# A change to a kernel

A Trainium2 kernel in raw Bass. Each change is traced through the code before it is run; then its result is given, and at the end why.

## The inputs

From the reference program:

~~~python
kernel_name = 'mk_adaln_d1_jaxref_r4_91c680'
~~~

The reference program's inputs, by name, type and shape:

~~~text
L0_attn_x: float32 [16, 512, 256]
L0_attn_Wq: float32 [512, 256]
L0_attn_Wkv_down: float32 [64, 256]
L0_attn_Wk_up: float32 [512, 64]
L0_attn_Wv_up: float32 [512, 64]
L0_attn_Wo: float32 [256, 512]
L0_ffn_Wr: float32 [256, 8]
L0_ffn_br: float32 [8]
L0_ffn_W1: float32 [8, 256, 1024]
L0_ffn_b1: float32 [8, 1024]
L0_ffn_W2: float32 [8, 1024, 256]
L0_ffn_b2: float32 [8, 256]
L0_ffn_gamma: float32 [256]
L0_ffn_beta: float32 [256]
L0_ffn_token_mask: int32 [4, 512]
L0_c: float32 [16, 256]
L0_wmod: float32 [256, 1536]
~~~

## The kernel

This version passes the check below. Parts that the changes do not touch are left out, as marked.

~~~python
import math
# ... lines 2 to 8 stand in the diff
NB, T, D = 16, 512, 256
H, R = 8, 64
KC = D // P
TC = T // P
NT = NB * T
NCH = NT // P
E, F = 8, 1024
CAP = -(-NT * 5 // (E * 4))
BLK = 256
SPARES = BLK
EPS = 1e-5
# ... lines 20 to 26 stand in the diff
class Stream:
    def __init__(self, sem, per, step, base):
        self.sem, self.per, self.step, self.base = sem, per, step, base
    def done(self, ins):
        ins.then_inc(self.sem, self.step)
    def wait(self, eng, b, k):
        value = b * (self.per * self.step) + (k + 1) * self.step + self.base
        if not isinstance(value, int) or value > self.base:
            eng.wait_ge(self.sem, value)
def start(eng, streams):
    for stream in streams:
        if stream.base:
            eng.sem_inc(stream.sem, stream.base)
# ... lines 40 to 43 left out
        self.sem, self.parity = sem, parity
    def done(self, ins):
        ins.then_inc(self.sem, 16)
    def wait(self, eng, b):
        eng.wait_ge(self.sem, b * 8 + (16 - 8 * self.parity))
class Chain:
    def __init__(self, eng, sem):
        self.eng, self.sem, self.n = eng, sem, 0
# ... lines 52 to 59 left out
def build_program(nc, ap, out):
    top = ExitStack()
    with top:
        def sb(name, shape, dt=F32, ctx=top):
            return ctx.enter_context(nc.sbuf_tensor(name, shape, dt))
        def sem(name, ctx=top):
            return ctx.enter_context(nc.semaphore(name))
        PS = top.enter_context(nc.psum_tensor("PS", [P, 8, 512], F32))
        h2_dram = nc.dram_tensor("h2_rows", [NT + SPARES, D + E], F32).ap()
        acc_dram = nc.dram_tensor("acc_rows", [NT + SPARES, D], F32).ap()
        mod_dram = nc.dram_tensor("mod_rows", [NB, 5, D], F32).ap()
        m = dict(PS=PS, h2_dram=h2_dram, acc_dram=acc_dram, mod_dram=mod_dram)
        m["X1"] = sb("X1", [P, NCH, D])
        m["IDENT"] = sb("IDENT", [P, P])
        m["LOGITS"] = sb("LOGITS", [P, NCH, E])
        m["SAME"], m["LOWER"] = sb("SAME", [P, P]), sb("LOWER", [P, P])
        for k, shape in (("RANK8", [P, E]), ("IOT", [P, P]), ("SPARE", [P, E * CAP // P]), ("TOK1", [P, 2, NCH]), ("ECOL", [P, 1]),
                         ("PIDX", [P, 1]), ("LOW8", [P, 1]), ("NEED", [P, BASE - 1]), ("NBLEV", [P, NBLV]),
                         ("LEVEL", [P, NDIG, BASE]), ("STEP", [P, NDIG, BASE]), ("MOVE", [P, NDIG, BASE])):
            m[k] = sb(k, shape)
        with ExitStack() as attn:
            def sba(name, shape, dt=F32):
                return sb(name, shape, dt, attn)
            for k, shape, dt in (
# ... lines 84 to 88 left out
                    ("SA", [P, KC, NB], F32), ("CA1", [P, KC, NB], F32),
                    ("K2", [P, 2, T], F32R), ("Q2", [P, H, T], F32R),
# ... lines 91 to 94 left out
        m["GBG"], m["s_gbg"] = sb("GBG", [P, NB, D]), sem("tgbg")
        m["INFO"], m["GATEp"] = sb("INFO", [1, 3 * E + 2], I32), sb("GATEp", [P, 7])
        m["s_w1"], m["s_w2"], m["s_b"] = Stream(sem("fw1"), 1, 16, 0), Stream(sem("fw2"), 1, 16, 0), sem("fb")
        with nc.Block() as block:
            with ExitStack() as kept:
                def sbk(name, shape, dt=F32):
                    return sb(name, shape, dt, kept)
                m["IDX"] = sbk("IDX", [P, E * CAP // P], U32)
# ... lines 103 to 111 left out
def attention(nc, ap, m, sem, sb):
    PS, IDENT, X1, LOGITS = m["PS"], m["IDENT"], m["X1"], m["LOGITS"]
    AH, AL, DH, DL, GH, GL, WR, BR = (m[k] for k in ("AH", "AL", "DH", "DL", "GH", "GL", "WR", "BR"))
    x_rows = ap["L0_attn_x"].rearrange("b (c p) n -> p (b c) n", p=P)
    NHI, NLO = sb("NHI", [P, KC, T], F32R), sb("NLO", [P, KC, T], F32R)
    MODB = sb("MODB", [P, 4, D])
    K1, K2 = sb("K1", [P, 2, T], F32R), m["K2"]
    V1, ONE = m["V1"], m["ONE"]
    Q1, Q2 = sb("Q1", [P, H, T], F32R), m["Q2"]
    NMAX, MROW = sb("NMAX", [P, 2, 2 * TC]), sb("MROW", [2 * TC, P], F32R)
    PF, SF = sb("PF", [P, 2 * TC, T]), sb("SF", [P, 2, 2, T])
    SPAN = (NB - 4) * TC * D
    def late(offset, *shape, rows=P):
        size = math.prod(shape)
        assert offset + size <= SPAN
        flat = X1[0:rows, 4 * TC:NCH, :].rearrange("p c n -> p (c n)")[:, offset:offset + size]
        if len(shape) == 2:
            return flat.rearrange("p (j n) -> p j n", j=shape[0])
        return flat
    WQ, WK, WD = late(0, H, D, rows=R), late(2048, H, R, rows=R), late(2560, D, rows=R)
    C, SG, ST = late(2816, D, rows=NB), late(3072, D, rows=NB), late(3328, KC, NB)
    DIFF, DIFM = late(3360, P).bitcast(I32), late(3488, P).bitcast(I32)
# ... lines 134 to 140 stand in the diff
    modt_ps = PS[:, 1, 0:4 * NB].rearrange("p (j b) -> p j b", j=4)
    wdt_ps = PS[:, 2, 0:KC * R].rearrange("p (k r) -> p k r", k=KC)
    def pair_ps(j):
        return PS[:, 3 * (j // 2), (j % 2) * D:(j % 2 + 1) * D]
    s_c, s_wmt, s_wa, s_wm, s_wo, s_gb, s_wr = (sem(x) for x in ("s_c", "s_wmt", "s_wa", "s_wm", "s_wo", "s_gb", "s_wr"))
    s_id, s_zero, s_const, s_keypad, s_pad, s_diff, s_mask = (sem(x) for x in ("s_id", "s_zero", "s_const", "s_keypad", "s_pad", "s_diff", "s_mask"))
# ... lines 147 to 151 left out
    XF, RDEN = sb("XF", [P, T]), sb("RDEN", [P, T // 32])
    XH, XL = sb("XH", [P, H // 2, T], F32R), sb("XL", [P, H // 2, T], F32R)
    XN1, H2 = sb("XN1", [P, TC, D]), sb("H2", [P, TC, D])
    LTF = sb("LTF", [P, T])
    YT = sb("YT", [P, 2, D])
    NF, H2T = sb("NF", [P, KC, T]), sb("H2T", [P, TC, KC, P])
# ... lines 158 to 162 left out
    def S(name, per, step=1, base=1):
        streams.append(Stream(sem(name), per, step, base))
# ... lines 165 to 180 left out
    s_mdma, m["s_h2out"] = S("mdma", H // 2, 16), S("h2out", 2, 16)
    s_h2out = m["s_h2out"]
    def st_bank(n):
        return PS[:, n % 2, :]
    def mx_bank(n):
        return PS[:, 2 + n % 2, :]
    def num_bank(p):
        return PS[:, 4 + p % 2, :]
# ... lines 189 to 218 left out
    def exists(b):
        return not isinstance(b, int) or 0 <= b < NB
    def job_bank(job):
        return PS[:, 6 + banks[job], :]
    def final(b):
        return isinstance(b, int) and b == NB - 1
    final_den, FINAL_PROJ = mx_bank(0), (0, 1, 3, 4)
    s_hmul2, s_hadd2 = sem("hmul2"), sem("hadd2")
    def proj_bank(b, job):
        return PS[:, FINAL_PROJ[job[1]], :] if final(b) else job_bank(job)
# ... lines 229 to 242 left out
    def batches(eng, body, first=3, looped=NB - 6):
# ... lines 244 to 249 left out
        for b in range(first + looped, NB + 2):
            body(b, b % 2)
    with nc.Block() as block:
        @block.sync
        def _(sp):
            def load_x(b, par, row):
                sp.dma_start(X1[:, bass.ds(row, TC), :], x_rows[:, bass.ds(row, TC), :]
                             ).then_inc(s_xin[par].sem, 16)
# ... lines 258 to 268 left out
            for j, name in enumerate(("L0_ffn_gamma", "L0_ffn_beta")):
                sp.dma_start(GB[:, j, :], ap[name].partition_broadcast(NB)).then_inc(s_gb, 16)
# ... lines 271 to 273 left out
            for row in range(NT, NT + SPARES, P):
                sp.dma_start(m["h2_dram"][row:row + P, :], ZERO).then_inc(s_out, 16)
                sp.dma_start(m["acc_dram"][row:row + P, :], ZERO[:, 0:D]).then_inc(s_out, 16)
            def body(b, par):
                if not (isinstance(b, int) and b == -2) and exists(b + 3):
                    row = snap(sp, (b + 3) * TC)
                    s_stat[0].wait(sp, b + 1, 2 * TC - 1)
                    load_x(b + 3, 1 - par, row)
                for n in range(UNITS):
# ... lines 283 to 297 left out
                    for _, pb in due((MOD_AT,), b, n):
                        row = snap(sp, pb)
                        s_gbb.wait(sp, pb - 1, TC - 1)
                        sp.dma_start(MODB[:, :, :], m["mod_dram"][bass.ds(row, 1), 0:4, :].rearrange("a j n -> (a j) n").partition_broadcast(P)
                                     ).then_inc(s_modin[(par - MOD_AT // UNITS) % 2].sem, 16)
            batches(sp, body)
        @block.gpsimd
        def _(pool):
            pool.memset(IDENT[:, :], 0.0).then_inc(s_id, 1)
            pool.wait_ge(s_id, 1)
            pool.affine_select(out=IDENT[:, :], in_=IDENT[:, :], compare_op=ALU.not_equal, fill=1.0, base=0,
                               pattern=[[-1, P]], channel_multiplier=1).then_inc(s_id, 1)
# ... lines 310 to 314 left out
            pool.iota(DIFF, pattern=[[1, P]], base=P, channel_multiplier=-1).then_inc(s_diff, 1)
# ... lines 316 to 318 left out
            def norm_scale(b):
# ... lines 320 to 322 left out
                cols, k, st = slice(0 if new else TC, 2 * TC if old else TC), scale_of(b), s_norm
                mean, var = MV[:, cols, 0], MV[:, cols, 1]
                v, y, t, nmr = (x[:, cols] for x in (NV, NY, NTMP, NB1))
                eps, half, one5, neg1 = (x[:, cols] for x in (EPSC, HALF, ONE5, NEG1))
# ... lines 327 to 363 left out
            def routing_constants():
                n = [0]
                def link(ins):
                    ins.then_inc(s_rc, 1)
                    n[0] += 1
                    pool.wait_ge(s_rc, n[0])
                f32 = dict(allow_small_or_imprecise_dtypes=True)
                RANK8, IOT, SPARE, TOK1, NEED, NBLEV = (m[x] for x in ("RANK8", "IOT", "SPARE", "TOK1", "NEED", "NBLEV"))
                LEVEL, STEP, MOVE = (m[x] for x in ("LEVEL", "STEP", "MOVE"))
                link(pool.iota(RANK8[:, :], pattern=[[-1, E]], base=E, channel_multiplier=0, **f32))
                link(pool.iota(ECOLI, pattern=[[0, 1]], base=0, channel_multiplier=1))
                link(pool.iota(m["PIDX"][:, :], pattern=[[0, 1]], base=0, channel_multiplier=1, **f32))
# ... lines 376 to 388 stand in the diff
                link(pool.tensor_tensor(COUNT, COUNT, SIGN, ALU.mult))
                link(pool.memset(MID2[:, :, 0:BY_DVE + 1], 0.0))
                for half in range(2):
                    link(pool.memset(MID2[:, half, BY_DVE + 1:], 0.5 * weight(NDIG // 2 * (half + 1) - 1)))
                link(pool.memset(NEED[:, 0:BY_DVE], float(CAP)))
                link(pool.memset(NEED[:, BY_DVE:], float(2 * CAP - NT)))
                for j, blocks in enumerate((0, 0, 2, 3, 4)):
                    link(pool.memset(NBLEV[:, j:j + 1], float(2 * blocks * BLK - NT)))
                for d in range(NDIG):
                    link(pool.tensor_scalar(STEP[:, d, :], SIGN, weight(d), None, ALU.mult))
                    link(pool.tensor_scalar(LEVEL[:, d, :], COUNT, weight(d), None, ALU.mult))
                for half in range(2):
                    rows = slice(NDIG // 2 * half, NDIG // 2 * (half + 1))
                    link(pool.tensor_tensor(LEVEL[:, rows, :], LEVEL[:, rows, :],
                                            MID2[:, half:half + 1, :].broadcast_to([P, NDIG // 2, BASE]), ALU.add))
# ... lines 404 to 407 left out
            def body(b, par):
                for n in range(UNITS):
# ... lines 410 to 420 left out
                    for job in [x for x in ORDER if x[0] == "n1t" and (at_slot(x) + LAG["n1t"]) % UNITS == n]:
                        idx, jb = job[1], b + job[2]
                        if exists(jb):
                            s_nhi.wait(pool, jb, idx)
                            s_q.wait(pool, jb - 1, 3)
                            s_nlo.done(pool.tensor_tensor(NLO[:, idx, :], NF[:, idx, :], NHI[:, idx, :].bitcast(F32),
                                                          ALU.subtract))
                    if n % 8 == (XH_AT + 1) % 8:
                        xb, p = unit(b, n - XH_AT - 1)
                        p = p // 8
                        if exists(xb) and not (final(xb) and p == H // 2 - 1):
                            s_xhi.wait(pool, xb, p)
                            s_proj.wait(pool, xb - 1, TC - 1)
                            s_xlo.done(pool.tensor_tensor(XL[:, p, :], XF[:, :], XH[:, p, :].bitcast(F32), ALU.subtract))
# ... lines 435 to 448 left out
            s_xn2.wait(pool, NB - 1, TC - 1)
            for c in range(TC):
                add_beta(NB - 1, c)
        @block.scalar
        def _(act):
# ... lines 454 to 456 left out
            for j in range(2):
                act.activation(DH[:, :, j * R:(j + 1) * R], wdt_ps, ACT.Copy).then_inc(s_aset, 1)
            act.activation(C[:, 0:1], C[:, 1:2], ACT.Exp)
            def body(b, par):
                for n in range(UNITS):
                    at = (b, n) if isinstance(b, int) else None
                    if at == (-1, 8):
                        act.wait_ge(s_pset, A_DONE)
                        for k in range(KC):
                            act.activation(AH[:, k, :], PS[:, 4 + k, :], ACT.Copy, scale=float(R) ** -0.5).then_inc(s_aset, 1)
                        act.wait_ge(s_dset, SA_DONE)
                    if at == (-1, 12):
                        act.wait_ge(s_pset, WOT_T)
                        for j in range(2):
                            act.activation(WOT[:, 2 * j:2 * j + 2, :], PS[:, 3 * j, :].rearrange("p (j n) -> p j n", j=2),
                                           ACT.Copy).then_inc(s_aset, 1)
                    if at == (-1, 13):
                        act.wait_ge(s_pset, G_DONE)
                        for j in range(2):
                            act.activation(GH[:, 2 * j:2 * j + 2, :], PS[:, 3 * j, :].rearrange("p (j n) -> p j n", j=2),
                                           ACT.Copy).then_inc(s_aset, 1)
                    if at == (-1, 26):
                        act.wait_ge(s_pset, MODS)
                        for j, raw in ((0, PS[0:NB, 1, 0:D]), (2, PS[0:NB, 1, D:2 * D]), (1, PS[0:NB, 0, 0:D]), (4, PS[0:NB, 0, D:2 * D])):
                            act.activation(MR[:, j, :], raw, ACT.Copy).then_inc(s_aset, 1)
# ... lines 482 to 486 left out
                    for job, odds in [(job, odds) for job in ORDER for odds, lag in ACTS.get(job[0], ()) if (at_slot(job) + lag) % UNITS == n]:
# ... lines 488 to 493 left out
                        jp = (par + off) % 2
                        if kind == "mrow":
                            s_mt.wait(act, jb, idx)
                            s_mdma.wait(act, jb, idx - 1)
                            s_mrow.done(act.activation(MROW[:, :], bank[0:2 * TC, 0:P], ACT.Copy))
                        elif kind == "q":
                            s_q.wait(act, jb, idx)
                            s_st.wait(act, jb - 1, 8 * idx + 7)
                            for odd in odds:
                                for half in range(2):
                                    s_qhi.done(act.activation(Q1[half * R:(half + 1) * R, 2 * idx + odd, :],
                                                              bank[odd * R:(odd + 1) * R, :], ACT.Copy))
                        elif kind == "lat":
                            s_lat.wait(act, jb, 0)
                            s_st.wait(act, jb - 2, UNITS - 1)
                            s_latc.done(act.activation(K1[0:R, jp, :], bank[0:R, :], ACT.Copy))
                            s_vt.wait(act, jb - 1, 0)
                            s_latc.done(act.activation(LTF[:, :], bank, ACT.Copy))
                            s_latc.wait(act, jb, 0)
                            s_latc.done(act.activation(K2[0:R, jp, :], K1[0:R, jp, :].bitcast(F32), ACT.Copy))
                        elif kind == "vt":
                            s_vt.wait(act, jb, 0)
                            s_pv.wait(act, jb - 2, TC * (H // 2) - 1)
                            s_v.done(act.activation(V1[:, jp, :, :],
                                                      bank.rearrange("p (c r) -> p c r", c=TC)[:, :, 0:R], ACT.Copy))
                        elif kind == "n1t":
                            s_n1t.wait(act, jb, idx)
                            s_nlo.wait(act, jb - 1, idx)
                            s_nf.done(act.activation(NF[:, idx, :], bank, ACT.Identity,
                                                     bias=m["SA"][:, idx, bass.ds(jb, 1)], scale=m["CA1"][:, idx, bass.ds(jb, 1)]))
# ... lines 524 to 541 left out
                    for c, pb in due(XN2_AT, b, n):
                        s_norm.wait(act, scale_of(pb + 1), NORM_OPS - 1)
                        s_h2out.wait(act, pb - 1, 1)
# ... lines 545 to 556 left out
        def _(dve):
# ... lines 558 to 642 left out
            def body(b, par):
                pb, pp, nb = b - 1, 1 - par, b + 2
                for n in range(UNITS):
# ... lines 646 to 719 left out
                    for c, nb in due([x - 2 * UNITS for x in STAT_AT], b, n) if at is None or b != -1 else [(c, 1) for c in range(TC) if n == 13]:
                        if c == 0:
                            s_xin[par].wait(dve, nb)
# ... lines 723 to 725 left out
        def _(pe):
# ... lines 727 to 770 left out
            def body(b, par):
                for n in range(UNITS):
# ... lines 773 to 800 left out
                    if exists(tb):
                        (p, odd, c), kp = split(u), (par + (n + 1) // UNITS) % 2
# ... lines 803 to 808 left out
                        keys = slice(c * P, (c + 1) * P)
# ... lines 810 to 812 left out
                    if exists(tb):
                        h, c, kp = u // TC, u % TC, (par + (n + AHEAD) // UNITS) % 2
# ... lines 815 to 819 left out
                    for job in JOBS.get(n, []):
# ... lines 821 to 826 left out
                        jp = (par + off) % 2
# ... lines 828 to 830 left out
                        elif kind == "q":
                            s_nhi.wait(pe, jb, KC - 1)
                            s_nlo.wait(pe, jb, KC - 1)
                            cols = slice(2 * idx * R, 2 * (idx + 1) * R)
                            for k in range(KC):
                                last = hi_lo_matmul(pe, bank, (AH[:, k, cols], AL[:, k, cols]),
# ... lines 837 to 877 left out
                    if n % 4 == PV_AT % 4:
                        tb, u = unit(b, n - PV_AT)
                        if exists(tb):
                            p, vp = u // 8, (par + (n - PV_AT) // UNITS) % 2
# ... lines 882 to 912 left out
def route(nc, ap, m, sem, sb, block):
    PS, IDENT, LOGITS = m["PS"], m["IDENT"], m["LOGITS"]
    NS = NCH // TC
    SLOTC = E * CAP // P
    RING = 8
    STEPS = 2 * NCH // RING
    FAR = 4.0 * NT
    EQ, OH1, OH2, L2 = (sb(x, [P, NCH, E]) for x in ("EQ", "OH1", "OH2", "L2"))
    KEY = sb("KEY", [P, TC, NS, E])
    M1, M2, I1, I2, EX, W1, W2, DEN = (sb(x, [P, NCH]) for x in ("M1", "M2", "I1", "I2", "EX", "W1", "W2", "DENr"))
    HI, LO, LOW, SGN, EQT, RANK, SEL, SCAN, DST, ZT = (
        sb(x, [P, T]) for x in ("HI", "LO", "LOW", "SGN", "EQT", "RANK", "SEL", "SCAN", "DST", "ZT"))
    SAME, LOWER, ONES, BEFORE = m["SAME"], m["LOWER"], sb("ONES", [P, P]), sb("BEFORE", [P, P])
    RANK8, IOT, SPARE, TOK1, ECOL, PIDX, LOW8 = (m[x] for x in ("RANK8", "IOT", "SPARE", "TOK1", "ECOL", "PIDX", "LOW8"))
    LEVEL, STEP, MOVE, NEED, NBLEV = (m[x] for x in ("LEVEL", "STEP", "MOVE", "NEED", "NBLEV"))
    CAND, CNTS, NEXTC = sb("CAND", [P, 2, BASE]), sb("CNTS", [P, BASE - 1]), sb("NEXTC", [P, BASE])
    PASS, DIG = sb("PASS", [P, BASE - 1]), sb("DIG", [P, 1])
# ... lines 930 to 971 stand in the diff
        pool.tensor_scalar(PICK[:, :], IOT[:, 0:E], PRIOR[:, 0:1], OVER[:, 0:1], ALU.is_equal, ALU.mult).then_inc(s_nbp, 1)
        pool.tensor_scalar(LASTB[:, :], BLOCKS[:, :], -1.0, None, ALU.add).then_inc(s_nbp, 1)
        pool.wait_ge(s_nbp, 3)
        for j, which in enumerate((PIDX, LASTB, FIRSTB)):
            pool.tensor_scalar(TABLE[:, j * E:(j + 1) * E], PICK[:, :], which[:, :], None, ALU.mult).then_inc(s_nbp, 1)
            pool.wait_ge(s_nbp, 4 + j)
        pool.tensor_scalar(TABLE[:, 3 * E:3 * E + 1], OVER[:, 0:1], 1.0, None, ALU.mult).then_inc(s_nbp, 1)
# ... lines 979 to 992 stand in the diff
        act.wait_ge(s_pool, POOL_CONSTS)
        act.activation(SGN[:, :], HI[:, :], ACT.Sign, bias=ONES[:, 0:1], accum_out=ASG[:, :]).then_inc(s_asg, 1)
        def blocks(d):
            if d == 1:
                act.wait_ge(s_nbt, 1)
                act.activation(TOTAL[:, :], asg_ps, ACT.Copy).then_inc(s_nba, 1)
            if d == 2:
                act.wait_ge(s_nbt, 2)
                act.activation(PRIOR[:, :], prior_ps, ACT.Copy, accum_out=FIRSTB[:, :]).then_inc(s_nba, 1)
                act.activation(JUNKB[:, :], OVER[:, :], ACT.Copy, accum_out=BLOCKS[:, :]).then_inc(s_nba, 1)
        for d in range(NDIG):
            if d % (NDIG // 2) == 0:
                act.wait_ge(s_split, 3 if d else 1)
            act.wait_ge(s_db, d + 1)
            for j in range(BY_DVE + 1, BASE):
                act.activation(JUNK[j - 1][:, :], (LOW if d >= NDIG // 2 else HI)[:, :], ACT.Sign, bias=CAND[:, d % 2, j:j + 1],
                               accum_out=CNTS[:, j - 1:j]).then_inc(s_cnta, 1)
# ... lines 1010 to 1022 stand in the diff
        sp.dma_start(m["B1R"][:, :], ap["L0_ffn_b1"].rearrange("e (f p) -> (e f) p", p=P)).then_inc(m["s_b"], 16)
        sp.dma_start(m["B2"][:, :, :], ap["L0_ffn_b2"].partition_broadcast(P)).then_inc(m["s_b"], 16)
        sp.dma_start(m["GBG"][:, :, :], m["mod_dram"][:, 4, :].partition_broadcast(P)).then_inc(m["s_gbg"], 16)
        sp.wait_ge(s_key, TC)
        rows = m["h2_dram"][0:NT, D:D + E].rearrange("(c q p) e -> q p c e", p=P, q=TC)
        for q in range(TC):
            sp.dma_start(rows[q], KEY[:, q, :, :]).then_inc(s_tab, 16)
        sp.wait_ge(s_info, 1)
# ... lines 1031 to 1037 left out
    def _(pe):
# ... lines 1039 to 1044 left out
        for d in range(NDIG):
            pe.wait_ge(s_cnt, BY_DVE * (d + 1))
            pe.wait_ge(s_cnta, (BASE - 1 - BY_DVE) * (d + 1))
            pe.matmul(cnt_ps, SAME[:, :], CNTS[:, :], start=True, stop=True).then_inc(s_sum, 1)
            if d == 1:
                pe.wait_ge(s_pool, BEFORE_AT)
# ... lines 1051 to 1057 left out
        pe.wait_ge(s_tot, 1)
        pe.matmul(tot_ps, SAME[:, :], CNT[:, 3:4], start=True, stop=True)
        pe.matmul(off_ps, LOWER[:, :], CNT[:, 2:3], start=True, stop=True).then_inc(s_sum, 1)
        pe.wait_ge(s_tot, 2)
        pe.matmul(off_ps, LOWER[:, :], CNT[:, 5:6], start=True, stop=True).then_inc(s_sum, 1)
        pe.wait_ge(s_tot, 3)
# ... lines 1064 to 1079 stand in the diff
        def link(ins):
            ins.then_inc(s_dve, 1)
            n[0] += 1
            dve.wait_ge(s_dve, n[0])
        rank8 = RANK8[:, :].unsqueeze(1).broadcast_to([P, NCH, E])
        link(dve.tensor_reduce(M1[:, :], LOGITS[:, :, :], AX.X, ALU.max))
        link(dve.tensor_tensor(EQ[:, :, :], LOGITS[:, :, :], by_expert(M1[:, :]), ALU.is_equal))
        link(dve.tensor_tensor(EQ[:, :, :], EQ[:, :, :], rank8, ALU.mult))
        link(dve.tensor_reduce(I1[:, :], EQ[:, :, :], AX.X, ALU.max))
        link(dve.tensor_tensor(OH1[:, :, :], rank8, by_expert(I1[:, :]), ALU.is_equal))
        link(dve.scalar_tensor_tensor(out=L2[:, :, :], in0=OH1[:, :, :], scalar=-3.0e38, in1=LOGITS[:, :, :],
                                      op0=ALU.mult, op1=ALU.add))
        link(dve.tensor_reduce(M2[:, :], L2[:, :, :], AX.X, ALU.max))
        link(dve.tensor_tensor(DEN[:, :], M2[:, :], M1[:, :], ALU.subtract))
        dve.sem_inc(s_dd, 1)
        link(dve.tensor_tensor(EQ[:, :, :], L2[:, :, :], by_expert(M2[:, :]), ALU.is_equal))
        link(dve.tensor_tensor(EQ[:, :, :], EQ[:, :, :], rank8, ALU.mult))
        link(dve.tensor_reduce(I2[:, :], EQ[:, :, :], AX.X, ALU.max))
        link(dve.tensor_tensor(OH2[:, :, :], rank8, by_expert(I2[:, :]), ALU.is_equal))
# ... lines 1099 to 1106 left out
        dve.wait_ge(s_pool, POOL_CONSTS)
# ... lines 1108 to 1111 left out
        m["s_h2out"].wait(dve, NB - 1, 1)
# ... lines 1113 to 1118 left out
        def digit(d):
            half, par, last = d // (NDIG // 2), d % 2, d % (NDIG // 2) == NDIG // 2 - 1
            dve.wait_ge(s_db, d + 1)
            for j in range(1, BY_DVE + 1):
                dve.tensor_scalar(JUNK[j - 1][:, :], (HI, LOW)[half][:, :], CAND[:, par, j:j + 1], None, ALU.is_ge, ALU.add,
                                  accum_out=CNTS[:, j - 1:j]).then_inc(s_cnt, 1)
            dve.tensor_tensor(NEXTC[:, :], CAND[:, par, :], MOVE[:, d, :], ALU.add).then_inc(s_ab, 1)
# ... lines 1126 to 1129 left out
            if d == 6:
                dve.wait_ge(s_nbt, 3)
                dve.tensor_copy(m["INFO"][:, :], table_ps[0:1, :]).then_inc(s_info, 1)
# ... lines 1133 to 1136 left out
            dve.scalar_tensor_tensor(out=CAND[:, 1 - par, :], in0=STEP[:, d, :], scalar=DIG[:, :], in1=NEXTC[:, :],
# ... lines 1138 to 1142 left out
        dve.scalar_tensor_tensor(out=LOW[:, :], in0=HI[:, :], scalar=CAND[:, NDIG // 2 % 2, 0:1], in1=LO[:, :], op0=ALU.subtract,
# ... lines 1144 to 1150 left out
        link(dve.tensor_scalar(EQT[:, :], LOW[:, :], thr, None, ALU.is_equal, ALU.add, accum_out=CNT[:, 2:3]))
# ... lines 1152 to 1155 left out
        link(dve.scalar_tensor_tensor(out=RANK[:, :], in0=SGN[:, :], scalar=FAR, in1=SCAN[:, :], op0=ALU.mult, op1=ALU.add))
        dve.wait_ge(s_sum, NDIG + 1)
        link(dve.tensor_scalar(CNT[:, 4:5], tot_ps, 0.5, float(CAP - NT // 2), ALU.mult, ALU.add))
        link(dve.tensor_tensor(CNT[:, 4:5], CNT[:, 4:5], off_ps, ALU.subtract))
# ... lines 1160 to 1164 left out
        link(dve.scalar_tensor_tensor(out=DST[:, :], in0=SCAN[:, :], scalar=CNT[:, 6:7], in1=SEL[:, :],
                                      op0=ALU.add, op1=ALU.mult))
# ... lines 1167 to 1169 left out
        def to_integers(j):
            link(dve.tensor_scalar(DI[:, j, :], D12[:, j, :], float(BIG), None, ALU.add))
# ... lines 1172 to 1174 left out
        def to_floats(j):
            dve.wait_ge(s_dv, 4 * j + 2)
            dve.tensor_copy(AF[:, j, :], AI[:, j, :]).then_inc(s_dv, 1)
            dve.tensor_copy(BF[:, j, :], BI[:, j, :]).then_inc(s_dv, 1)
            dve.wait_ge(s_dv, 4 * j + 4)
        def second(j):
            if j == 0:
                link(dve.tensor_tensor(EQ[:, :, :], by_tok, by_expert(D12[:, 0, :]), ALU.is_equal))
            elif j == 1:
                link(dve.scalar_tensor_tensor(out=EQ[:, :, :], in0=EQ[:, :, :], scalar=float(BIG), in1=by_tok,
# ... lines 1185 to 1189 left out
            elif j == 4:
                to_places(1)
            elif j == 5:
                to_floats(1)
        link(dve.tensor_reduce(D12[:, 0, :], by_tok, AX.X, ALU.min))
# ... lines 1195 to 1215 stand in the diff
        streams.append(Stream(sem(name), per, step, base))
        return streams[-1]
    FC, BT = F // P, BLK // P
    x = {}
    for k, per in (("w1h", 2), ("w2h", 1), ("w1l", 2), ("w2l", 1)):
# ... lines 1221 to 1223 left out
    x["gx"], x["sc"], x["tok"] = S("fgx", 1, 16 * BT, 0), S("fsc", BT, 16, 0), S("ftok", 4)
# ... lines 1225 to 1227 left out
    m["xs"], m["xstreams"], m["s_init"], m["s_idx"] = x, streams, sem("finit"), sem("fidx")
# ... lines 1229 to 1233 left out
def half_of_inner(j):
    return slice(j * (F // 2), (j + 1) * (F // 2))
def high_weights_1(act, m, a):
    m["s_w1"].wait(act, a, 0)
    for j in range(2):
        cols = half_of_inner(j)
        m["xs"]["w1h"].done(act.activation(m["W1H"][:, :, cols], m["W1F"][:, :, cols], ACT.Copy))
def high_weights_2(act, m, a):
    m["s_w2"].wait(act, a, 0)
    m["xs"]["w2h"].done(act.activation(m["W2H"][:, :, :], m["W2F"][:, :, :], ACT.Copy))
def low_weights_1(dve, m, a, j):
    cols = half_of_inner(j)
    m["xs"]["w1h"].wait(dve, a, j)
    m["xs"]["w1l"].done(dve.tensor_tensor(m["W1L"][:, :, cols], m["W1F"][:, :, cols], m["W1H"][:, :, cols].bitcast(F32), ALU.subtract))
# ... lines 1248 to 1252 left out
def first_scatter(pool, m):
    start(pool, m["xstreams"])
    s_init = m["s_init"]
    for k in ("TOKP", "TOKG", "TOKS", "TOKN"):
        pool.iota(m[k][:, :].bitcast(I32), pattern=[[P, BLK // P]], base=NT, channel_multiplier=1).then_inc(s_init, 1)
    pool.memset(m["YS"][:, :, :], 0.0).then_inc(s_init, 1)
    pool.memset(m["GATEp"][:, :], 0.0).then_inc(s_init, 1)
    pool.memset(m["NOUGHT"][:, :], 0).then_inc(s_init, 1)
    pool.wait_ge(s_init, 7)
    scatter(pool, m)
def experts(nc, ap, m, sem, sb, block):
    PS, IDENT, IDX, INFO = m["PS"], m["IDENT"], m["IDX"], m["INFO"]
# ... lines 1265 to 1278 left out
    s_w1h, s_w2h, s_w1l, s_w2l, s_gx, s_sc, s_tok = (m["xs"][x] for x in ("w1h", "w2h", "w1l", "w2l", "gx", "sc", "tok"))
# ... lines 1280 to 1282 left out
    xt_bank = PS[:, 0, :]
    xt = xt_bank.rearrange("p (k n) -> p k n", k=KC)
    def h_bank(f):
        return PS[:, 1 + f % 4, 0:BLK]
    def y_bank(t):
        return PS[:, 5 + t, 0:D]
# ... lines 1289 to 1313 left out
    def _(pool):
# ... lines 1315 to 1324 left out
        def block(e, a, g, k):
# ... lines 1326 to 1329 left out
            s_tok.done(pool.tensor_copy(TOKN[:, :], IDX[:, bass.ds(e * (CAP // P) + k * BT, BT)]))
# ... lines 1331 to 1340 left out
        m["s_h2out"].wait(pool, NB - 1, 1)
        def first(e, a, g):
            pool.wait_ge(m["s_idx"], 1)
        each(pool, first, block, block)
        total = pool.value_load(INFO[0:1, 3 * E + 1:3 * E + 2], min_val=2, max_val=E * MAXB)
        for late in range(2):
            g = total + late
# ... lines 1348 to 1355 left out
    def _(act):
# ... lines 1357 to 1363 left out
        act.activation(B1[:, :], xt_bank[:, 0:E * FC], ACT.Copy).then_inc(s_b1, 1)
# ... lines 1365 to 1422 left out
    def _(pe):
# ... lines 1424 to 1430 left out
        def mm1(g, f):
            s_gelu.wait(pe, g, f - 4)
            cols = slice(f * P, (f + 1) * P)
# ... lines 1434 to 1471 left out
def last_norm(nc, out, m, sem, sb, block):
    X1, PS, GBG, s_gbg = m["X1"], m["PS"], m["GBG"], m["s_gbg"]
    GROUPS = (2, 4, 4, 4, 2)
    FIRST = [sum(GROUPS[:j]) * TC for j in range(len(GROUPS) + 1)]
    STEPS, VAR_DONE, PAIRS, BANKS = 10, 6, NCH // 2, 8
    A = sb("A", [P, NCH, D])
    S6 = sb("S6", [P, NCH, 6])
    VAR, DEL, SUM, Y, TMP, NMR = (sb(x, [P, NCH]) for x in ("VAR", "DELt", "SUMt", "Yr", "TMP", "NMR"))
    GATE, HALF = sb("GATEt", [P, NB]), sb("HALFt", [P, NCH])
    s_half = sem("thalf")
    s_in, s_first = [sem(f"tin{b}") for b in range(NB)], [sem(f"tfirst{c}") for c in range(TC)]
# ... lines 1483 to 1490 left out
    def _(sp):
# ... lines 1492 to 1502 left out
        sp.wait_ge(s_out, 16 * NB)
    @block.vector
    def _(dve):
# ... lines 1506 to 1513 left out
        def step(j, k):
            cols = slice(FIRST[j], FIRST[j + 1])
# ... lines 1516 to 1520 left out
            elif k == 1:
                dve.tensor_tensor(d, mean_e, mean_o, ALU.subtract).then_inc(s_step, 1)
            elif k == 2:
                dve.wait_ge(s_step, STEPS * j + 1)
                dve.scalar_tensor_tensor(out=v, in0=m2_o, scalar=1.0 / D, in1=t, op0=ALU.mult, op1=ALU.add).then_inc(s_step, 1)
            elif k == 3:
                dve.wait_ge(s_step, STEPS * j + 3)
# ... lines 1528 to 1530 left out
            elif k == 5:
                dve.wait_ge(s_step, STEPS * j + 4)
# ... lines 1533 to 1536 left out
            elif k == 7:
                dve.wait_ge(s_step, STEPS * j + 7)
                dve.scalar_tensor_tensor(out=t, in0=t, scalar=-0.5, in1=v, op0=ALU.mult, op1=ALU.mult).then_inc(s_step, 1)
            elif k == 8:
                dve.wait_ge(s_step, STEPS * j + 8)
                dve.scalar_tensor_tensor(out=y, in0=t, scalar=1.5, in1=y, op0=ALU.add, op1=ALU.mult).then_inc(s_step, 1)
            elif k == 9:
                dve.wait_ge(s_step, STEPS * j + 9)
                dve.scalar_tensor_tensor(out=nmr, in0=s, scalar=-0.5, in1=y, op0=ALU.mult, op1=ALU.mult).then_inc(s_step, 1)
        def scale(q):
            dve.wait_ge(s_xn, 2 * q + 2)
            dve.tensor_tensor(A[:, 2 * q:2 * q + 2, :], pair_bank(q).rearrange("p (c n) -> p c n", c=2),
                              GBG[:, 2 * q // TC:2 * q // TC + 1, :].broadcast_to([P, 2, D]), ALU.mult).then_inc(s_mul, 1)
        dve.wait_ge(s_gbg, 16)
        for j in range(len(GROUPS) + 2):
# ... lines 1552 to 1555 left out
            early, late = slots * 3 // 8, slots - slots * 11 // 16
# ... lines 1557 to 1572 left out
    def _(act):
        for j in range(len(GROUPS)):
            act.wait_ge(s_step, STEPS * (j + 1))
            for c in range(FIRST[j], FIRST[j + 1]):
                if c % 2 == 0 and c // 2 >= BANKS:
                    act.wait_ge(s_mul, c // 2 - BANKS + 1)
                act.activation(pair_bank(c // 2)[:, c % 2 * D:(c % 2 + 1) * D], A[:, c, :], ACT.Identity,
                               scale=Y[:, c:c + 1], bias=NMR[:, c:c + 1]).then_inc(s_xn, 1)
    @block.gpsimd
    def _(pool):
        pool.memset(HALF[:, :], -0.5).then_inc(s_half, 1)
        pool.wait_ge(s_half, 1)
        def power(j):
            cols = slice(FIRST[j], FIRST[j + 1])
            pool.wait_ge(s_step, STEPS * j + VAR_DONE)
            pool.tensor_tensor(Y[:, cols], VAR[:, cols], HALF[:, cols], ALU.pow).then_inc(s_pow, 1)
# ... lines 1589 to 1609 left out
~~~

## The check

Each version is built for the chip and then run in the instruction-level simulator with its race detector on. The run must end, and the outputs must be finite and agree with the reference within bounds. A version can fail by a data race, a semaphore race, a deadlock, NaN or inf, wrong values, a read of memory that it has not written, or a refusal by the build. The simulator fills memory that was never written with NaN and refuses most reads of bytes that still belong to an earlier tile.

## Change 1, to the kernel above

~~~diff
--- before.py
+++ after.py
@@ -2,7 +2,7 @@
 from contextlib import ExitStack
 import concourse.bass as bass
 from concourse import mybir
-F32, F32R = mybir.dt.float32, mybir.dt.float32r
+F32, F32R, F16 = mybir.dt.float32, mybir.dt.float32r, mybir.dt.float16
 U32, I32 = mybir.dt.uint32, mybir.dt.int32
 ALU, ACT, AX = mybir.AluOpType, mybir.ActivationFunctionType, mybir.AxisListType
 P = 128
@@ -20,7 +20,7 @@
 UNITS = H * TC
 BIG = 127 * P
 NDIG, HALF_BITS, BASE, BY_DVE = 10, 15, 8, 4
-MID, AT_MID = NT // 2, 3.0 * NT / 4
+QUART = NT // 4
 NBLV = CAP // BLK
 def weight(d):
     return float(BASE ** (NDIG // 2 - 1 - d % (NDIG // 2)) << (HALF_BITS if d < NDIG // 2 else 0))
@@ -134,7 +134,7 @@
     WM, WO, WV = late(3616, KC, 6 * D), late(6688, KC, H * R), late(7712, H // 2, R)
     WOT, GB, MR = late(8224, H // 2, D), late(9248, 2, D, rows=NB), late(9760, 5, D, rows=NB)
     MA = late(11040, 2, D, rows=NB)
-    ZTOK, SIGN, COUNT, MID2 = late(11552, 2 * NCH), late(11680, BASE), late(11688, BASE), late(11696, 2, BASE)
+    SIGN, COUNT, MID2 = late(11680, BASE), late(11688, BASE), late(11696, 2, BASE)
     ECOLI = late(11712, 1).bitcast(I32)
     ZERO = MODB[:, :, :].rearrange("p j n -> p (j n)")[:, 0:D + E]
     silu_ps = PS[:, 0, 0:KC * NB].rearrange("p (k b) -> p k b", k=KC)
@@ -376,13 +376,11 @@
                 link(pool.tensor_scalar(m["LOW8"][:, :], m["PIDX"][:, :], float(E), None, ALU.is_lt))
                 link(pool.iota(IOT[:, :], pattern=[[1, P]], base=0, channel_multiplier=0, **f32))
                 link(pool.iota(SPARE[:, :].rearrange("p (k t) -> p k t", t=SPARES // P), pattern=[[0, E * CAP // SPARES], [P, SPARES // P]],
-                               base=NT + 1 - MID, channel_multiplier=1, **f32))
+                               base=NT, channel_multiplier=1, **f32))
                 for j in range(2):
-                    link(pool.iota(TOK1[:, j, :].rearrange("p (a b) -> p a b", a=TC), pattern=[[P, TC], [TC * P, NCH // TC]], base=1 - MID,
-                                   channel_multiplier=1, **f32))
-                tok = TOK1[:, :, :].rearrange("p j n -> p (j n)")
-                link(pool.tensor_scalar(ZTOK, tok, 0.0, AT_MID, ALU.is_equal, ALU.mult))
-                link(pool.tensor_tensor(tok, tok, ZTOK, ALU.add))
+                    for k in range(4):
+                        link(pool.iota(TOK1[:, j, :].rearrange("p (a k b) -> p k a b", a=TC, k=4)[:, k, :, :], pattern=[[P, TC], [TC * P, NB // 4]],
+                                       base=1 if k % 2 else -QUART, channel_multiplier=1, **f32))
                 link(pool.memset(SIGN[:, 0:BY_DVE + 1], 1.0))
                 link(pool.memset(SIGN[:, BY_DVE + 1:], -1.0))
                 link(pool.iota(COUNT, pattern=[[1, BASE]], base=0, channel_multiplier=0, **f32))
@@ -930,42 +928,48 @@
     CNT, SUMS = sb("CNT", [P, 8]), sb("SUMS", [P, 2])
     D12 = sb("D12", [P, 2, NCH])
     DI, AI, BI = (sb(x, [P, 2, NCH], U32) for x in ("DI", "AI", "BI"))
-    AF, BF = sb("AF", [P, 2, NCH]), sb("BF", [P, 2, NCH])
+    AF, BF = sb("AF", [P, 2, NCH], F16), sb("BF", [P, 2, NCH], F16)
     with ExitStack() as digits:
         BITS = digits.enter_context(nc.sbuf_tensor("BITS", [P, 2, T], U32))
         JUNK = [digits.enter_context(nc.sbuf_tensor(f"JUNK{j}", [P, T], F32)) for j in range(BASE - 1)]
-    OB, OE, OA = sb("OB", [P, 2, RING, P], F32R), sb("OE", [P, 2, RING, SLOTC]), sb("OA", [P, 2, RING, SLOTC], F32R)
-    RPOOL = 5
-    ZP = sb("ZP", [P, P])
-    LF, LM = sb("LF", [P, SLOTC]), sb("LM", [P, SLOTC])
+    OB, OE, OA = (sb(x, [P, 2, w, RING], F16) for x, w in (("OB", P), ("OE", SLOTC), ("OA", SLOTC)))
+    NUMB, TOK16 = sb("NUMB", [P, P, RING], F16), sb("TOK16", [P, 2 * NCH], F16)
+    sb("SPACE", [P, 3 * T + 192])
+    ZP = sb("ZP", [P, P], F16)
+    LW, LP, LBASE = sb("LW", [P, 2, SLOTC]), sb("LP", [P, 2, SLOTC]), sb("LBASE", [P, 2, SLOTC])
     ASG, TOTAL, OVER, PRIOR, FIRSTB, BLOCKS, LASTB = (
         sb(x, [P, w]) for x, w in (("ASG", 1), ("TOTAL", 1), ("OVER", NBLV), ("PRIOR", NBLV), ("FIRSTB", 1), ("BLOCKS", 1), ("LASTB", 1)))
     JUNKB, PICK, TABLE = sb("JUNKB", [P, NBLV]), sb("PICK", [P, E]), sb("TABLE", [P, 3 * E + 2])
     s_pool, s_dve, s_exp, s_key, s_tab = (sem(x) for x in ("s_rpool", "s_rdve", "s_rexp", "s_rkey", "s_rtab"))
     s_kt, s_sum, s_cnt, s_tot, s_dt = (sem(x) for x in ("s_rkt", "s_rsum", "s_rcnt", "s_rtot", "s_rdt"))
-    s_ob, s_oa, s_oe, s_oact, s_mm, s_list, s_dd = (sem(x) for x in ("s_rob", "s_roa", "s_roe", "s_roact", "s_rmm", "s_rlist", "s_rdd"))
+    s_ob, s_oa, s_oe, s_mm, s_list = (sem(x) for x in ("s_rob", "s_roa", "s_roe", "s_rmm", "s_rlist"))
+    s_dd = sem("s_rdd")
     s_cnta, s_split, s_db, s_ab, s_info, s_sgn = (sem(x) for x in ("s_rcnta", "s_rsplit", "s_rdb", "s_rab", "s_rinfo", "s_rsgn"))
     s_asg, s_nbp, s_nba, s_nbt, s_iot, s_dv = (sem(x) for x in ("s_rasg", "s_rnbp", "s_rnba", "s_rnbt", "s_riot", "s_rdv"))
-    ZEROS, BEFORE_AT, POOL_CONSTS = 3, 5, 5
+    ZEROS, BEFORE_AT, POOL_CONSTS = 3, 5, 7
     m["s_tab"] = s_tab
     kt_ps = PS[:, 0, :]
     cnt_ps, off_ps, tot_ps = PS[:, 1, 0:BASE - 1], PS[:, 2, 0:1], PS[:, 3, 0:1]
     dt_ps = PS[:, 4, :]
-    list_ps, iot_ps = PS[:, 5, 0:SLOTC], PS[:, 7, 0:P]
+    lists = PS[:, 5:8:2, 0:SLOTC]
+    list_ps = [PS[:, 5 + 2 * h, 0:SLOTC] for h in range(2)]
     asg_ps, prior_ps, table_ps = PS[:, 6, 0:1], PS[:, 6, 8:8 + NBLV], PS[:, 6, 16:16 + 3 * E + 2]
-    af, bf, tok = (x[:, :, :].rearrange("p j n -> p (j n)") for x in (AF, BF, TOK1))
+    af, bf = (x[:, :, :].rearrange("p j n -> p (j n)") for x in (AF, BF))
     def by_expert(x):
         return x.unsqueeze(2).broadcast_to([P, NCH, E])
     @block.gpsimd
     def _(pool):
         pool.memset(ONES[:, :], 1.0).then_inc(s_pool, 1)
         pool.memset(ZT[:, :], 0.0).then_inc(s_pool, 1)
+        m["s_h2out"].wait(pool, NB - 1, 1)
         pool.memset(ZP[:, :], 0.0).then_inc(s_pool, 1)
         pool.wait_ge(s_pool, ZEROS)
         pool.memset(BEFORE[:, :], 1.0).then_inc(s_pool, 1)
         pool.wait_ge(s_pool, ZEROS + 1)
         pool.affine_select(out=BEFORE[:, :], in_=BEFORE[:, :], compare_op=ALU.is_gt, fill=0.0, base=0,
                            pattern=[[1, P]], channel_multiplier=-1).then_inc(s_pool, 1)
+        for h in range(2):
+            pool.tensor_scalar(LBASE[:, h, :], SPARE[:, :], -1.0, float(QUART * (1 + 2 * h)), ALU.mult, ALU.add).then_inc(s_pool, 1)
         pool.wait_ge(s_nba, 1)
         pool.tensor_scalar(OVER[:, :], NBLEV[:, :], TOTAL[:, :], LOW8[:, :], ALU.is_lt, ALU.mult).then_inc(s_nbp, 1)
         pool.wait_ge(s_nba, 3)
@@ -979,14 +983,9 @@
         pool.wait_ge(s_nbp, 7)
         pool.tensor_scalar(TABLE[:, 3 * E + 1:3 * E + 2], BLOCKS[:, :], 1.0, None, ALU.mult).then_inc(s_nbp, 1)
         first_scatter(pool, m)
-        for j in range(STEPS):
-            pool.wait_ge(s_oe, j + 1)
-            pool.tensor_tensor(OA[:, j % 2, 0:RPOOL, :], OE[:, j % 2, 0:RPOOL, :],
-                               tok[:, j * RING:j * RING + RPOOL].unsqueeze(2).broadcast_to([P, RPOOL, SLOTC]),
-                               ALU.mult).then_inc(s_oa, 1)
+        pool.wait_ge(s_info, 1)
     @block.scalar
     def _(act):
-        act.activation(iot_ps, IOT[:, :], ACT.Copy).then_inc(s_iot, 1)
         act.wait_ge(s_dd, 1)
         act.activation(EX[:, :], DEN[:, :], ACT.Exp).then_inc(s_exp, 1)
         act.wait_ge(s_split, 1)
@@ -1010,13 +1009,13 @@
             blocks(d)
         act.wait_ge(s_ab, 2 * NDIG + 2)
         act.activation(SGN[:, :], LOW[:, :], ACT.Sign, bias=CAND[:, NDIG % 2, 0:1], scale=-1.0, accum_out=CNT[:, 1:2]).then_inc(s_sgn, 1)
+        m["s_h2out"].wait(act, NB - 1, 1)
+        act.activation(NUMB[:, :, :], IOT[:, :].unsqueeze(2).broadcast_to([P, P, RING]), ACT.Copy).then_inc(s_iot, 1)
+        act.activation(TOK16[:, :], TOK1[:, :, :].rearrange("p j n -> p (j n)"), ACT.Copy).then_inc(s_iot, 1)
+        act.wait_ge(m["s_init"], 7)
         high_weights_1(act, m, 0)
         high_weights_2(act, m, 0)
-        for j in range(STEPS):
-            act.wait_ge(s_oe, j + 1)
-            for r in range(RPOOL, RING):
-                act.activation(OA[:, j % 2, r, :], OE[:, j % 2, r, :], ACT.Copy,
-                               scale=tok[:, j * RING + r:j * RING + r + 1]).then_inc(s_oact, 1)
+        act.wait_ge(s_info, 1)
         m["s_h2out"].wait(act, NB - 1, 1)
     @block.sync
     def _(sp):
@@ -1064,16 +1063,17 @@
         for q in range(TC):
             last = pe.transpose(dt_ps[:, q * P:(q + 1) * P], DST[:, q * P:(q + 1) * P], IDENT[:, :])
         last.then_inc(s_dt, 1)
-        for par in range(2):
-            pe.matmul(list_ps, ZP[:, :], ZP[:, 0:SLOTC], start=(par == 0), stop=False).then_inc(s_mm, 1)
+        for h in range(2):
+            pe.matmul(list_ps[h], ZP[:, :], ZP[:, 0:SLOTC], start=True, stop=False).then_inc(s_mm, 1)
         for j in range(STEPS):
             pe.wait_ge(s_ob, j + 1)
             pe.wait_ge(s_oa, j + 1)
-            pe.wait_ge(s_oact, (RING - RPOOL) * (j + 1))
             for r in range(RING):
-                last = pe.matmul(list_ps, OB[:, j % 2, r, :], OA[:, j % 2, r, :], start=False, stop=False)
+                last = pe.matmul(list_ps[j % 2], OB[:, j % 2, :, r], OA[:, j % 2, :, r], start=False, stop=False)
             last.then_inc(s_mm, 1)
-        pe.matmul(list_ps, ZP[:, :], ZP[:, 0:SLOTC], start=False, stop=True).then_inc(s_list, 1)
+        for h in range(2):
+            last = pe.matmul(list_ps[h], ZP[:, :], ZP[:, 0:SLOTC], start=False, stop=True)
+        last.then_inc(s_list, 1)
     @block.vector
     def _(dve):
         n = [0]
@@ -1195,21 +1195,27 @@
         to_integers(0)
         to_places(0)
         to_floats(0)
-        dve.wait_ge(s_iot, 1)
+        dve.wait_ge(s_iot, 2)
         for j in range(STEPS):
+            cols = slice(j * RING, (j + 1) * RING)
             dve.wait_ge(s_mm, j + 1)
-            dve.tensor_tensor(OE[:, j % 2, :, :], iot_ps[:, 0:SLOTC].unsqueeze(1).broadcast_to([P, RING, SLOTC]),
-                              af[:, j * RING:(j + 1) * RING].unsqueeze(2).broadcast_to([P, RING, SLOTC]), ALU.is_equal).then_inc(s_oe, 1)
-            dve.tensor_tensor(OB[:, j % 2, :, :], iot_ps.unsqueeze(1).broadcast_to([P, RING, P]),
-                              bf[:, j * RING:(j + 1) * RING].unsqueeze(2).broadcast_to([P, RING, P]), ALU.is_equal).then_inc(s_ob, 1)
+            dve.tensor_tensor(OE[:, j % 2, :, :], NUMB[:, 0:SLOTC, :], af[:, cols].unsqueeze(1).broadcast_to([P, SLOTC, RING]),
+                              ALU.is_equal).then_inc(s_oe, 1)
+            dve.tensor_tensor(OB[:, j % 2, :, :], NUMB[:, :, :], bf[:, cols].unsqueeze(1).broadcast_to([P, P, RING]),
+                              ALU.is_equal).then_inc(s_ob, 1)
+            dve.wait_ge(s_oe, j + 1)
+            dve.tensor_tensor(OA[:, j % 2, :, :], OE[:, j % 2, :, :], TOK16[:, cols].unsqueeze(1).broadcast_to([P, SLOTC, RING]),
+                              ALU.mult).then_inc(s_oa, 1)
             second(j)
+        dve.wait_ge(m["s_init"], 7)
         low_weights_1(dve, m, 0, 0)
         dve.wait_ge(s_list, 1)
-        link(dve.scalar_tensor_tensor(out=LF[:, :], in0=list_ps, scalar=0.0, in1=SPARE[:, :], op0=ALU.is_equal, op1=ALU.mult))
-        link(dve.tensor_scalar(LM[:, :], list_ps, AT_MID, -AT_MID, ALU.is_equal, ALU.mult))
-        link(dve.tensor_tensor(LF[:, :], LF[:, :], LM[:, :], ALU.add))
-        dve.scalar_tensor_tensor(out=m["IDX"][:, :], in0=list_ps, scalar=float(MID - 1), in1=LF[:, :], op0=ALU.add,
-                                 op1=ALU.add).then_inc(m["s_idx"], 1)
+        dve.tensor_scalar(LW[:, :, :], lists, 0.0, None, ALU.is_gt)
+        link(dve.scalar_tensor_tensor(out=LP[:, :, :], in0=lists, scalar=0.0, in1=LBASE[:, :, :], op0=ALU.not_equal, op1=ALU.mult))
+        link(dve.tensor_tensor(LP[:, :, :], LP[:, :, :], LW[:, :, :], ALU.subtract))
+        link(dve.tensor_tensor(LP[:, :, :], lists, LP[:, :, :], ALU.add))
+        link(dve.tensor_tensor(LP[:, 0, :], LP[:, 0, :], LP[:, 1, :], ALU.add))
+        dve.tensor_tensor(m["IDX"][:, :], LP[:, 0, :], SPARE[:, :], ALU.add).then_inc(m["s_idx"], 1)
 def expert_tiles(m, sem, sb):
     streams = []
     def S(name, per, step=1, base=1):
~~~

### Trace

1. The hunks, in the diff's order.
   - The header adds `F16`. `MID`, `AT_MID` give way to `QUART`.
   - `ZTOK` goes from the late X1 area.
   - `SPARE` base becomes NT. `TOK1` is built by eight iotas.
   - Route tiles: `AF`, `BF`, `OB`, `OE`, `OA`, `ZP` become F16. `NUMB`, `TOK16`, `SPACE`, `LW`, `LP`, `LBASE` are new. `s_oact` goes, and `POOL_CONSTS` becomes 7. The lists sit in banks 5 and 7, and `iot_ps` goes.
   - Pool: an h2out wait before `ZP`, two `LBASE` ops, and the OA loop becomes a wait on `s_info`.
   - ACT: the `iot_ps` write and OA loop go. `NUMB`, `TOK16` and waits on h2out, `s_init`, `s_info` are added.
   - PE: two accumulation groups.
   - DVE: F16 compares, the OA product, a `s_init` wait and a new decode into `IDX`.

2. Constants: NT=8192, NCH=64, CAP=1280, SLOTC=80, QUART=2048, RING=8, STEPS=16. Does the `TOK1` encoding match its columns? Column n = a*16+k*4+b, and the old pattern gives token (4k+b)*512+a*128+p = 2048k+local, with local in 0..2047. The new iota writes local+1 for odd k (1..2048) and local-2048 for even k (-2048..-1). None is zero, and each integer of magnitude up to 2048 is exact in F16.

3. Does each step feed the right list? Step 0 has columns 0..7, k=0,1. Step 1 has columns 8..15, k=2,3. Step 8 starts half 1 at column 64 with k=0,1, and step 15 has k=2,3. So `list_ps[j % 2]` holds quarters 2h and 2h+1.

4. Decode. `LBASE` = QUART*(1+2h) - SPARE. For k=2h, v=local-2048 and v+2048(1+2h) = 4096h+local, the token. For k=2h+1, v=local+1 and `LW`=1 removes the one: 2048(1+2h)+local, the token. An empty list contributes 0. The sum plus `SPARE` gives the token, or the spare row if both lists are empty. Old spare: (NT+1-MID)+(MID-1)=NT, and the new base is NT. All intermediates are small fp32 integers, exact.

5. F16 indices. An unselected entry has DST 0, so in half 0 DI is BIG=16256, whose high part is 127 and low part 0. 127 matches none of `NUMB[:, 0:SLOTC]`, values 0..79. Selected parts are at most 127. `NUMB` copies IOT 0..127, exact. Products of a one-hot and a token stay exact, and PE sums into fp32 PSUM.

6. Space and overlays. BITS is 4096 bytes and the seven JUNK tiles 14336, 18432 together. New: OB 4096, OE 2560, OA 2560, NUMB 2048, TOK16 256, SPACE 1728*4=6912, again 18432. So `ZP` and everything after it lie past the junk area, as before. AF and BF shrink by 512 bytes; ZP and the L tiles grow by 1024. Net growth is 512 bytes.

7. `NUMB` is at offset 9216..11264 and `TOK16` to 11520: on JUNK2 (8192..10240) and JUNK3 (10240..12288). Those are written by DVE for j=3,4. Can ACT write `NUMB` while DVE still writes them? ACT first does `act.wait_ge(s_ab, 2 * NDIG + 2)`, which it needs for the final CAND; DVE's digit-9 junk ops precede that digit's `s_ab` increments, and VectorE's queue is strict FIFO. The hidden lines after the digits show no junk use, and none can be assumed. ACT's own JUNK4..6 begin at 12288, under SPACE only.

8. Does shifting tiles put early writers on H2 bytes still leaving by DMA? `ZP` now follows `m["s_h2out"].wait(pool, NB - 1, 1)`. ASG, written by ACT, follows `act.wait_ge(s_pool, POOL_CONSTS)`. Pool increments: ONES, ZT, ZP =3, BEFORE two =5, LBASE two =7. Seven includes ZP, hence the h2out wait. PICK and TABLE follow on Pool. `NUMB` has its own wait. `LBASE` reaches DVE through its wait for 7. PE's BEFORE_AT stays 5, right for the affine_select.

9. Ring semaphores. PE increments `s_mm` twice with the zero matmuls, then once a step. DVE waits j+1: step 0 needs 1, step 1 needs 2, step 2 needs 3, meaning PE finished step 0 and its buffers. Step 15 needs 16; PE has reached 2+14=16 after step 13. OE to OA: `dve.wait_ge(s_oe, j + 1)` separates them. PE waits `s_ob` and `s_oa` at j+1, each incremented once a step. AF half 1 is ready at j=5, before step 8.

10. PSUM. Each group starts in its own bank, 5 and 7, so one start does not clear the other's bits; the Trainium skill's PSUM page states that the clearing covers only the bank written. `iot_ps` left bank 7. After the loop both closing matmuls precede `s_list`, and PE matmuls complete in program order. The read `PS[:, 5:8:2, 0:SLOTC]` steps banks along the free dimension, and each decode op has only one PSUM input, as VectorE requires. `LW` has no increment, but the linked op after it does, and only then is `LW` read.

11. Removed waits. Pool's old `s_oe` wait also implied INFO was written; `pool.wait_ge(s_info, 1)` and ACT's twin replace it. The old path also ordered Pool's `start` increments on the expert streams ahead of DVE's `w1h` wait. Now ACT and DVE wait `s_init` at 7, after `start`; the seven increments are four iotas and three memsets. Apart from `XG` and `B1R`, PE consumes expert data only from those engines later.

12. Is there a cycle? Pool needs `s_nba` 3 from ACT in the digit loop, then PE's table work and DVE's digit 6 for `s_info`. ACT's `s_init` wait comes after its digit loop, and first_scatter waits on nothing of DVE's later work. DVE's `s_iot` 2 depends on ACT's SGN and h2out only. No cycle.

13. Operands: both matmul inputs are F16 with stride 8; the Trainium skill allows weight steps far beyond that. Writes to F16 are all in SBUF. The late expert tiles' layout over route tiles is in left-out lines, so it stays open.

14. Forecast: a pass. The riskiest new access is ACT's `NUMB` write over DVE's JUNK2 and JUNK3, closed by the `s_ab` wait. Remaining doubt sits in the unprinted layout and any unprinted use of a removed name.

Verdict before the run: it passes the check (chance of passing: 82 in 100).

### Result

The version passed the check. It also gave the right result on a Trainium2 chip.

## Why change 1 passed

A near version read memory that it had not written, or went out of bounds:

~~~text
RuntimeError: Attempt to read data for sbuf tensor ZP (id: 138) accessed memory that's potentially conflicting with
  - JUNK6 (line 934, 
~~~

From that version to this one:

~~~diff
--- before.py
+++ after.py
@@ -935,5 +935,5 @@
     OB, OE, OA = (sb(x, [P, 2, w, RING], F16) for x, w in (("OB", P), ("OE", SLOTC), ("OA", SLOTC)))
     NUMB, TOK16 = sb("NUMB", [P, P, RING], F16), sb("TOK16", [P, 2 * NCH], F16)
-    sb("SPACE", [P, 3 * T])
+    sb("SPACE", [P, 3 * T + 192])
     ZP = sb("ZP", [P, P], F16)
     LW, LP, LBASE = sb("LW", [P, 2, SLOTC]), sb("LP", [P, 2, SLOTC]), sb("LBASE", [P, 2, SLOTC])
@@ -1013,4 +1013,5 @@
         act.activation(NUMB[:, :, :], IOT[:, :].unsqueeze(2).broadcast_to([P, P, RING]), ACT.Copy).then_inc(s_iot, 1)
         act.activation(TOK16[:, :], TOK1[:, :, :].rearrange("p j n -> p (j n)"), ACT.Copy).then_inc(s_iot, 1)
+        act.wait_ge(m["s_init"], 7)
         high_weights_1(act, m, 0)
         high_weights_2(act, m, 0)
@@ -1207,4 +1208,5 @@
                               ALU.mult).then_inc(s_oa, 1)
             second(j)
+        dve.wait_ge(m["s_init"], 7)
         low_weights_1(dve, m, 0, 0)
         dve.wait_ge(s_list, 1)
~~~

The layout could most easily have broken where the new route tiles reuse the bytes of `BITS` and `JUNK`. Those take 4096 + 7*2048 = 18432 bytes per partition. `OB`, `OE`, `OA`, `NUMB` and `TOK16` take 4096 + 2560 + 2560 + 2048 + 256 = 11520. `sb("SPACE", [P, 3 * T + 192])` adds 6912, so `ZP` starts exactly at 18432.

The near version had `3 * T`, 6144 bytes. `ZP` then began at 17664 and ended at 17920, inside `JUNK6` (16384 to 18432). Pool clears `ZP` early, and ACT later writes `JUNK[j - 1]` with j=7 in every digit, over those zeros. The message names the read of `ZP` and the conflict with `JUNK6`. The reader is likely a PE zero matmul, since the message names no instruction. The deciding rule, that the simulator refuses most reads of a tile's bytes while they still belong to another tile that has overwritten them, comes from the message and the check's description; the sizes come from the code.

In the kernel before the change, the F32 ring tiles took 8192 + 5120 + 5120 = 18432 bytes, which kept `ZP` clear.

The two added `dve.wait_ge(m["s_init"], 7)` and `act.wait_ge(m["s_init"], 7)` concern stream starts; the message does not bear on them, and their lack alone was not run.

The trace in hindsight. Step 6 decided it: it summed both sides to 18432 bytes and placed `ZP` past the junk tiles. Step 11 explained the `s_init` waits. Step 14 ranked `NUMB` over JUNK2 and JUNK3 as riskiest, whereas the near run broke at `ZP`, already closed in step 6. Step 5's DST 0 for unselected entries, step 8's H2 overlay, step 11's "PE consumes expert data only from those engines later" and step 12's claim about `first_scatter` rested on left-out lines; step 7 leaned on them partly, and step 13 left the expert layout open. The pass settles the layout doubts for this build, and the chip run gave the right result.

To carry over. When tiles that overlay a released scratch area change dtype or size, add up both sides in bytes and check that a tile initialised before the scratch is last written, like `ZP`, starts beyond its end.
